# Earlier start of the first-layer own-row products in the quick path, with PSUM banks 6 and 7 and their handshakes rearranged

A Trainium2 kernel in raw Bass, reviewed for correctness before it was run.

## The reference

~~~python
import numpy as np
import jax
import jax.numpy as jnp
def _softmax(x, axis=-1):
    return jax.nn.softmax(x, axis=axis)
def _gelu(x):
    return jax.nn.gelu(x, approximate=True)
def _silu(x):
    return jax.nn.silu(x)
def _sigmoid(x):
    return jax.nn.sigmoid(x)
def _layernorm(x, axis=-1, eps=1e-05):
    m = jnp.mean(x, axis=axis, keepdims=True)
    v = jnp.var(x, axis=axis, keepdims=True)
    return (x - m) / jnp.sqrt(v + eps)
def _scatter_add(tgt, idx, src, axis=0):
    return tgt.at[idx].add(src)
def _segment_sum(src, seg, n):
    return jax.ops.segment_sum(src, seg, n)
kernel_name = 'mk_gnn_resnorm_d2_gnn_r32_d7d7f8'
def setup_inputs(seed: int=0):
    np.random.seed(seed)
    _w = jnp.asarray
    def _rec_inputs():
        import jax
        import jax.numpy as jnp
        _gk = jax.random.key(seed)
        x = -0.0002117 + 1 * jax.random.normal(jax.random.fold_in(_gk, 1), (3125, 256), jnp.float32)
        src = jax.random.randint(jax.random.fold_in(_gk, 2), (50000,), 0, 3125, jnp.int32)
        dst = jax.random.randint(jax.random.fold_in(_gk, 3), (50000,), 0, 3125, jnp.int32)
        _o = jnp.argsort(dst, stable=True)
        src = src[_o]
        dst = dst[_o]
        return (x, src, dst)
    x, src, dst = _rec_inputs()
    def _L0_gnn_setup():
        import jax, jax.numpy as jnp
        import numpy as np
        N = 3125
        E = 100000
        IN_DIM = 256
        def _edge_vals(rows):
            deg = jnp.zeros((N,), dtype=jnp.float32).at[rows].add(1.0)
            deg = jnp.where(deg == 0, 1.0, deg)
            return 1.0 / deg[rows]
        def _layer(x, rows, cols, vals, W, b):
            neigh = jax.ops.segment_sum(vals[:, None] * x[cols], rows, num_segments=N)
            cat = jnp.concatenate([x, neigh], axis=1)
            return jax.nn.relu(cat @ W.T + b)
        key = jax.random.key(seed)
        k1, k2, k3, k4, k5 = jax.random.split(key, 5)
        features = jax.random.normal(k1, (N, IN_DIM), dtype=jnp.float32)
        rows = jax.random.randint(k2, (E,), 0, N, dtype=jnp.int64)
        cols = jax.random.randint(k3, (E,), 0, N, dtype=jnp.int64)
        s0 = 1.0 / np.sqrt(2 * IN_DIM)
        W0 = jax.random.normal(k4, (256, 2 * IN_DIM), dtype=jnp.float32) * s0
        b0 = jnp.zeros((256,), dtype=jnp.float32)
        s1 = 1.0 / np.sqrt(2 * 256)
        W1 = jax.random.normal(k5, (256, 2 * 256), dtype=jnp.float32) * s1
        b1 = jnp.zeros((256,), dtype=jnp.float32)
        return {'features': features, 'rows': rows, 'cols': cols, 'W0': W0, 'b0': b0, 'W1': W1, 'b1': b1}
    _L0_gnn_all = _L0_gnn_setup()
    _L0_gnn_in = {k: v for k, v in _L0_gnn_all.items() if k in ('W0', 'b0', 'W1', 'b1')}
    del _L0_gnn_all
    def _L1_gnn_setup():
        import jax, jax.numpy as jnp
        import numpy as np
        N = 3125
        E = 50000
        IN_FEATS = 256
        OUT_FEATS = 256
        MAXK = 32
        def _maxk(x, k):
            _, idx = jax.lax.top_k(x, k)
            rows = jnp.arange(x.shape[0])[:, None]
            mask = jnp.zeros_like(x).at[rows, idx].set(1.0)
            return x * mask
        key = jax.random.key(seed)
        k1, k2, k3, k4, k5 = jax.random.split(key, 5)
        feat = jax.random.normal(k1, (N, IN_FEATS), dtype=jnp.float32)
        W_self = jax.random.normal(k2, (IN_FEATS, OUT_FEATS), dtype=jnp.float32) * (1.0 / np.sqrt(IN_FEATS))
        W_neigh = jax.random.normal(k3, (IN_FEATS, OUT_FEATS), dtype=jnp.float32) * (1.0 / np.sqrt(IN_FEATS))
        src = jax.random.randint(k4, (E,), 0, N, dtype=jnp.int64)
        dst = jax.random.randint(k5, (E,), 0, N, dtype=jnp.int64)
        return {'feat': feat, 'W_self': W_self, 'W_neigh': W_neigh, 'src': src, 'dst': dst}
    _L1_gnn_all = _L1_gnn_setup()
    _L1_gnn_in = {k: v for k, v in _L1_gnn_all.items() if k in ('W_self', 'W_neigh')}
    del _L1_gnn_all
    return {'x': x, 'src': src, 'dst': dst, 'L0_gnn_W0': _L0_gnn_in['W0'], 'L0_gnn_b0': _L0_gnn_in['b0'], 'L0_gnn_W1': _L0_gnn_in['W1'], 'L0_gnn_b1': _L0_gnn_in['b1'], 'L1_gnn_W_self': _L1_gnn_in['W_self'], 'L1_gnn_W_neigh': _L1_gnn_in['W_neigh']}
def reference(x, src, dst, L0_gnn_W0, L0_gnn_b0, L0_gnn_W1, L0_gnn_b1, L1_gnn_W_self, L1_gnn_W_neigh):
    import jax
    import jax.numpy as jnp
    def _L0_gnn_ref(features, rows, cols, W0, b0, W1, b1):
        import jax, jax.numpy as jnp
        import numpy as np
        N = 3125
        E = 100000
        IN_DIM = 256
        def _edge_vals(rows):
            deg = jnp.zeros((N,), dtype=jnp.float32).at[rows].add(1.0)
            deg = jnp.where(deg == 0, 1.0, deg)
            return 1.0 / deg[rows]
        def _layer(x, rows, cols, vals, W, b):
            neigh = jax.ops.segment_sum(vals[:, None] * x[cols], rows, num_segments=N)
            cat = jnp.concatenate([x, neigh], axis=1)
            return jax.nn.relu(cat @ W.T + b)
        vals = _edge_vals(rows)
        x = _layer(features, rows, cols, vals, W0, b0)
        x = _layer(x, rows, cols, vals, W1, b1)
        return x
    def _L1_gnn_ref(feat, W_self, W_neigh, src, dst):
        import jax, jax.numpy as jnp
        import numpy as np
        N = 3125
        E = 50000
        IN_FEATS = 256
        OUT_FEATS = 256
        MAXK = 32
        def _maxk(x, k):
            _, idx = jax.lax.top_k(x, k)
            rows = jnp.arange(x.shape[0])[:, None]
            mask = jnp.zeros_like(x).at[rows, idx].set(1.0)
            return x * mask
        n = feat.shape[0]
        h_self = feat @ W_self
        h_neigh = feat @ W_neigh
        h_sparse = _maxk(h_neigh, MAXK)
        msg = h_sparse[src]
        summed = jax.ops.segment_sum(msg, dst, num_segments=n)
        deg = jax.ops.segment_sum(jnp.ones((src.shape[0],), dtype=feat.dtype), dst, num_segments=n)
        neigh = summed / jnp.maximum(deg, 1.0)[:, None]
        return h_self + neigh
    x = _layernorm(x + _L0_gnn_ref(x, src, dst, L0_gnn_W0, L0_gnn_b0, L0_gnn_W1, L0_gnn_b1), axis=-1)
    x = _layernorm(x + _L1_gnn_ref(x, L1_gnn_W_self, L1_gnn_W_neigh, src, dst), axis=-1)
    return x
_drawn_inputs = setup_inputs
def setup_inputs(seed=0):
    import zlib
    import numpy as np
    out = dict(_drawn_inputs(seed))
    spreads = {'L0_gnn_b0': (0.0, 0.1), 'L0_gnn_b1': (0.0, 0.1)}
    factors = {}
    for name, (base, spread) in spreads.items():
        noise = np.random.default_rng([zlib.crc32(name.encode()), seed]).standard_normal(out[name].shape)
        drawn = base * np.exp(spread * noise) if base else spread * noise
        out[name] = jnp.asarray(drawn.astype(out[name].dtype))
    for name, factor in factors.items():
        out[name] = (out[name] * factor).astype(out[name].dtype)
    return out
~~~

## The kernel before

This version passed the check below.

Parts that the change does not touch are left out, as marked.

~~~python
from contextlib import ExitStack
import concourse.bass as bass
from concourse import mybir
N, E, F = 3125, 50000, 256
P = 125
NT = N // P
CH = E // P
PARTS = ((0, 112), (112, P))
BOTH = 16 * len(PARTS)
SLAB = N + 3
G = 4
W = 25
WT = P // W
NW = N // W
QW = 5
QKEY = NT * QW
QN = N // QW
QJ = 2
QS = P
SETS = [(0, 7), (7, 13), (13, 19), (19, 25)]
FILLS = len(SETS)
EW = 5 * P
EWP = EW + 3
XC = [0, 7, 13, 19, 25]
PICKS = [(0, 125), (125, QN)]
TWOS = (8, 12, 16, 20)
OWN = {t: [] for t in range(4)}
for _t in range(4, NT):
    _n = sum(map(len, OWN.values()))
    OWN[_t] = [_n, _n + 1] if _t in TWOS else [_n]
PACK = 128
KEEP = {0: 4, 1: 2, 2: 2, 3: 2}
KEY = NT * W
B0W = 13
EQ, EG = 4, CH // 4
YS = 2.0 ** 10
NSC = 8
NST = 16
PC = P + 1
REG = NT * PC
HELD = 8
CR = 6
ZG = 5
MAXK = 32
TINY = 2.0 ** -16
EPS = 1e-5
NEG = -3.0e38
ROUND = 12582912.0
TG = [4, 8, 5, 8]
TG0 = [0, 4, 12, 17]
DG = [(0, 9), (9, 17), (17, 25)]
F32, F16, I32, U16 = mybir.dt.float32, mybir.dt.float16, mybir.dt.int32, mybir.dt.uint16
ALU = mybir.AluOpType
ACT = mybir.ActivationFunctionType
X = mybir.AxisListType.X
ds = bass.ds
def gnn(nc, x, src, dst, w0, b0, w1, b1, wself, wneigh, out):
    ctx = ExitStack()
    with ctx:
        sem_names = set()
        def sem(name):
            assert name not in sem_names
            sem_names.add(name)
            return ctx.enter_context(nc.semaphore(name))
# ... lines 65 to 81 left out
        ones16 = keep("ones16", [P, 1], F16)
        scales = keep("scales", [128, 2 * NSC], F32)
        unscale = keep("unscale", [128, 8], F32)
        rdeg = [keep(f"rdeg{l}", [P, NT], F32) for l in range(2)]
# ... lines 86 to 88 left out
        epsy = keep("epsy", [P, 1], F32)
        xs32 = xs[:, :, :].bitcast(F32)
        shared_at = keep.at
        bld = Arena(shared_at, nc.sbuf_usable_end)
# ... lines 93 to 106 left out
        xstage = bld("xstage", [P, F], F32)
        own = bld("own", [P, 2, 2 * F], F32)
        x_junk = own[:, :, :].bitcast(F16).rearrange("p a f -> p (a f)")
        slab = [bld(f"slab{i}", [P, SLAB], F16) for i in range(2)]
        slab3 = [t[:, 0:N].rearrange("p (b d) -> p b d", d=P) for t in slab]
# ... lines 112 to 117 left out
        w_parts = [held[3 + l]("w_parts%d" % l, [128, 2, 2, 2 * F], F16) for l in range(2)]
        onesf = held[5]("onesf", [1, 128], F32)
        identf = held[5]("identf", [128, 128], F32)
        bcol = held[5]("bcol", [128, 2], F32)
        stat = held[5]("stat", [128, NST], F32)
        stat_r = held[5]("stat_r", [NST, 2], F32)
        sv = held[5]("sv", [1, 2, NST], F32)
        sparse_sum = held[5]("sparse_sum", [1, 1], F32)
        bound = held[5]("bound", [1, NSC], F32)
        bound2 = held[5]("bound2", [1, NSC], F32)
        svi = held[5]("svi", [1, 8], I32)
        sbits = held[5]("sbits", [1, 8], I32)
# ... lines 130 to 200 left out
        c_dram = nc.dram_tensor("c_dram", (NT, P, N), F16).ap()
        wparts_dram = nc.dram_tensor("wparts_dram", (2, 128, 8 * F), F16).ap()
        own_dram = nc.dram_tensor("own_dram", (NT, P, F), F32).ap()
        own1_dram = nc.dram_tensor("own1_dram", (NT, P, F), F32).ap()
        z_dram = nc.dram_tensor("z_dram", (NT, P, F), F32).ap()
        x_t = x.rearrange("(t p) f -> t p f", p=P)
        out_t = out.rearrange("(t p) f -> t p f", p=P)
        pair = [ctx.enter_context(nc.psum_tensor(f"pair{i}", [128, 8, 128], F32)) for i in range(2)]
        both = [t[:, :, :].rearrange("p (b w) c -> p b (w c)", b=2) for t in pair]
        bank = [pair[i // 2][:, 4 * (i % 2):4 * (i % 2) + 4, :].rearrange("p w c -> p (w c)") for i in range(4)]
        bank += [ctx.enter_context(nc.psum_tensor(f"bank{i}", [128, 512], F32)) for i in range(4, 8)]
# ... lines 212 to 272 left out
        def _(sp):
            def load_edges(j, e, first, more):
                by_row = e.rearrange("(p c) -> p c", c=EQ * P)
                sp.dma_start(edges_i[:, j, 0:EQ * P], by_row).then_inc(first, 16)
                sp.dma_start(edges_i[0:EG - 1, j, EQ * P:EW], by_row[1:EG, 0:P]).then_inc(more, 16)
                sp.dma_start(edges_i[EG - 1:EG, j, EQ * P:EW], by_row[0:1, 0:P]).then_inc(more, 16)
# ... lines 279 to 294 left out
            def store_own(t):
                sp.wait_ge(own_copied, t + 2)
                sp.dma_start(own_dram[t], own[:, t % 2, 0:F]).then_inc(own_stored[t % 2], 16)
            for t in range(NT - 1):
                for o in OWN[t]:
# ... lines 300 to 388 left out
        def _(pool):
# ... lines 390 to 399 left out
            nc.gpsimd.memset(shift128[:, :], float(PACK)).then_inc(const_ready, 1)
            nc.gpsimd.memset(identf[:, :], 0.0).then_inc(pool_step, 1)
            nc.gpsimd.memset(ident16[:, :], 0.0).then_inc(pool_step, 1)
            pool.wait_ge(pool_step, 2)
            nc.gpsimd.memset(identx[:, :], 0.0).then_inc(pool_step, 1)
            pool.wait_ge(pool_step, 3)
            for m, n in ((identf, 128), (ident16, PC), (identx, P)):
                nc.gpsimd.affine_select(out=m[:, :], in_=m[:, :], compare_op=ALU.not_equal, fill=1.0, base=0,
                                        pattern=[[-1, n]], channel_multiplier=1).then_inc(const_ready, 1)
            nc.gpsimd.memset(stat[:, :], 0.0).then_inc(const_ready, 1)
            nc.gpsimd.iota(iota128[:, :], [[1, 128]], base=0, channel_multiplier=0,
                           allow_small_or_imprecise_dtypes=True).then_inc(const_ready, 1)
# ... lines 412 to 414 left out
            for i in range(2):
                nc.gpsimd.memset(slab[i][:, N:SLAB], 0.0).then_inc(const_ready, 1)
            nc.gpsimd.memset(onesf[:, :], 1.0).then_inc(const_ready, 1)
            nc.gpsimd.memset(onesq[:, :], 1.0).then_inc(const_ready, 1)
            nc.gpsimd.iota(iota16[:, :], [[1, KEY]], base=0, channel_multiplier=0,
# ... lines 420 to 430 left out
            for c in range(2):
                w_eye = ws_nat[:, c, c * 128:(c + 1) * 128]
                nc.gpsimd.tensor_tensor(w_eye, w_eye, identf[:, :], ALU.add).then_inc(eye_added, 1)
            steps = [3]
            def step(ins):
# ... lines 436 to 438 left out
            def split_a0(t):
                pool.wait_ge(own_copied, t + 2)
                a0 = own[:, t % 2, F:2 * F]
                nc.gpsimd.tensor_copy(xs[:, t, 0:F], a0).then_inc(a0_hi, 1)
# ... lines 443 to 477 left out
        NCONST = 23
        @block.vector
        def _(dve):
# ... lines 481 to 543 left out
            for l in range(2):
                for h in range(2):
                    at = 6 + 2 * l + h
                    v.tensor_reduce(stat[:, at:at + 1], w_nat[:, l, h, :], X, ALU.add, apply_absolute_value=True).then_inc(w_sums, 1)
            unpack(0)
            dve.wait_ge(const_ready, NCONST)
# ... lines 550 to 566 left out
            def general_table():
# ... lines 568 to 580 left out
                v.engine_nop().then_inc(edge_keys, 2)
                step(v.tensor_reduce(wlim[:, 1, :], hi_f[:, 1], X, ALU.max))
                step(v.tensor_reduce(wlim[:, 0, :], hi_f[:, 1], X, ALU.min))
                for j in range(2):
                    for g in range(EQ):
                        last = v.tensor_scalar(wdiag[:, j, g, :], identf[0:EG, 0:EG], wlim[:, j, g:g + 1], None, ALU.mult)
                last.then_inc(diag_ready, 1)
                dve.wait_ge(keys_t, 1)
# ... lines 589 to 597 left out
                step(v.tensor_tensor(cover4[:, :], cover2[:, :], inc_f[:, :], ALU.mult))
                step(v.tensor_reduce(lim[:, 0:1], cover3[:, :], X, ALU.max))
                step(v.tensor_reduce(lim[:, 1:2], cover4[:, :], X, ALU.max))
                step(v.tensor_scalar(lim[:, 2:3], lim[:, 0:1], -1.0, float(CH), ALU.mult, ALU.add))
                step(v.tensor_tensor(lim[:, 3:4], lim[:, 1:2], lim[:, 2:3], ALU.subtract))
                step(v.tensor_scalar(lim[:, 4:5], lim[:, 3:4], 1.0 / G, (G - 1.0) / G + 0.5 / G - 0.5, ALU.mult, ALU.add))
                step(v.tensor_scalar(lim[:, 5:6], lim[:, 4:5], ROUND, -ROUND, ALU.add, ALU.add))
                v.tensor_scalar(lim[:, 6:7], lim[:, 5:6], 1.0, None, ALU.max).then_inc(win_lims, 1)
                dve.wait_ge(rows_t, 1)
                step(v.memset(rows[:, :, :], 0.0))
# ... lines 608 to 610 left out
                step(v.tensor_tensor_scan(rows[:, 1, 1:NW + 1], rows[:, 3, 0:NW], rows[:, 2, 0:NW], 0.0, ALU.mult, ALU.add))
                v.tensor_copy(table[:, :, :], rows[:, 0:2, :]).then_inc(table_ready, 1)
            def largest_x(c):
                dve.wait_ge(x_loaded[c], BOTH)
                v.tensor_reduce(stat[0:P, c:c + 1], xs32[:, XC[c]:XC[c + 1], :].rearrange("p t f -> p (t f)"), X, ALU.max,
                                apply_absolute_value=True).then_inc(stat_ready, 1)
            def largest_w():
                dve.wait_ge(b_loaded, 16)
                v.tensor_reduce(stat[:, 14:16], bcol[:, :].rearrange("p (h o) -> p h o", o=1), X, ALU.max,
                                apply_absolute_value=True).then_inc(stat_ready, 1)
                dve.wait_ge(wn_loaded, 16)
                v.tensor_reduce(stat[:, 12:14], wn_nat[:, :, :], X, ALU.max, apply_absolute_value=True
                                ).then_inc(stat_ready, 1)
                dve.wait_ge(eye_added, 2)
                v.tensor_reduce(stat[:, 10:12], ws_nat[:, :, :], X, ALU.max, apply_absolute_value=True
                                ).then_inc(stat_ready, 1)
            def bound_rows():
                dve.wait_ge(stat_psum, 1)
                v.tensor_reduce(stat_r[:, 0:1], bank[6][0:NST, 0:128], X, ALU.max).then_inc(stat_red, 1)
                v.tensor_reduce(stat_r[:, 1:2], bank[6][0:NST, 0:128], X, ALU.add).then_inc(stat_red, 1)
            def bounds():
                count = [0]
                def step(ins):
                    count[0] += 1
                    ins.then_inc(bound_step, 1)
                    dve.wait_ge(bound_step, count[0])
                dve.wait_ge(stat_row, 1)
                step(v.tensor_copy(sv[:, :, :], bank[6][0:1, 0:2 * NST].rearrange("p (a b) -> p a b", a=2)))
                step(v.tensor_scalar(sv[:, 0, 0:3].bitcast(I32), sv[:, 0, 0:3].bitcast(I32), 0.5, float((127 << 22) + (16 << 23)),
                                     ALU.mult, ALU.add))
                step(v.tensor_tensor(bound[:, :], sv[:, 0, 0::2], sv[:, 0, 1::2], ALU.max))
                step(v.tensor_tensor(bound[:, 0:1], bound[:, 0:1], bound[:, 1:2], ALU.max))
                step(v.scalar_tensor_tensor(bound[:, 1:2], bound[:, 0:1], bound[:, 3:4], bound[:, 7:8], ALU.mult, ALU.add))
                step(v.tensor_tensor(bound[:, 7:8], bound[:, 1:2], bound[:, 4:5], ALU.mult))
                step(v.tensor_tensor(sparse_sum[:, :], sv[:, 1, 12:13], sv[:, 1, 13:14], ALU.add))
                step(v.tensor_scalar(bound[:, 2:3], sparse_sum[:, :], 1.01 * F ** 0.5, None, ALU.mult))
                step(v.tensor_scalar(bound[:, 5:6], bound[:, 5:6], 1.0, None, ALU.add))
                step(v.tensor_scalar(bound2[:, :], bound[:, :], 1e-13, None, ALU.max))
                step(v.tensor_scalar(svi[:, 0:NSC], bound2[:, :].bitcast(I32), 0x7F800000, None, ALU.bitwise_and))
                step(v.tensor_scalar(sbits[:, 0:NSC], svi[:, 0:NSC], -1.0, float(268 << 23), ALU.mult, ALU.add))
                step(v.tensor_copy(srow[:, 0:NSC], sbits[:, 0:NSC].bitcast(F32)))
                v.tensor_scalar(srow[:, NSC:2 * NSC], svi[:, 0:NSC].bitcast(F32), 2.0 ** -14, None, ALU.mult).then_inc(scale_row, 1)
            def scales_out():
                dve.wait_ge(scale_psum, 1)
                v.tensor_copy(scales[:, :], bank[6][:, 32:32 + 2 * NSC]).then_inc(scale_ready, 1)
                dve.wait_ge(scale_ready, 1)
                v.tensor_tensor(unscale[:, 0:2], scales[:, NSC:NSC + 2], scales[:, NSC + 3:NSC + 5], ALU.mult
                                ).then_inc(unscale_ready, 1)
                v.tensor_scalar(unscale[:, 2:4], scales[:, NSC + 5:NSC + 7], 1.0 / YS, None, ALU.mult
                                ).then_inc(unscale_ready, 1)
                dve.wait_ge(unscale_ready, 2)
                v.tensor_tensor(unscale[:, 4:6], unscale[:, 0:2], scales[:, 1:NSC:6], ALU.mult).then_inc(unscale_ready, 1)
                v.tensor_tensor(unscale[:, 6:7], unscale[:, 3:4], scales[:, 2:3], ALU.mult).then_inc(unscale_ready, 1)
            def w_low(i):
                dve.wait_ge(w_hi, i + 1)
                hi, lo, w, by = halves(i)
                v.scalar_tensor_tensor(lo, w, by, hi, ALU.mult, ALU.subtract).then_inc(w_split, 1)
            def tr_copy(t, g):
                dve.wait_ge(tr_done, 4 * t + g + 1)
                v.tensor_copy(ct[:, TG0[g]:TG0[g] + TG[g], t, :], tr16[1][0:P, 0:TG[g], 0:PC]).then_inc(tr_free[1], 1)
            def general_hots(w):
                first = dve.value_load(table[0:1, 0, ds(w, 1)], min_val=0, max_val=CH)
                g0 = dve.value_load(table[0:1, 1, ds(w, 1)], min_val=0, max_val=NW * CH)
                g1 = dve.value_load(table[0:1, 1, ds(w + 1, 1)], min_val=0, max_val=NW * CH)
                off = woff[:, ds(w, 1)]
                with dve.Fori(g0, g1) as j:
                    chunk = nc.s_assert_within((j - g0) * G + first, 0, CH,
                                               skip_runtime_bounds_check_because="groups cover whole chunks up to the padding")
                    for k in range(G):
# ... lines 680 to 739 left out
            with dve.If(total < E):
# ... lines 741 to 751 left out
                with dve.Fori(1, NT) as t:
                    for u in range(WT):
                        general_hots(t * WT + u)
                        if u == 1:
                            v.tensor_copy(xstage[:, :], xs32[:, ds(t - 1, 1), :].rearrange("p o f -> p (o f)")).then_inc(own_staged, 1)
                first_trees()
            def invert(T):
# ... lines 759 to 779 left out
            for T in range(NT):
# ... lines 781 to 783 left out
                v.scalar_tensor_tensor(part[T % 2][:, F:2 * F], t2[T % 2][:, :], 0.0, part[T % 2][:, 0:F],
                                       ALU.max, ALU.subtract).then_inc(lo_ready, 1)
                if T + 1 < NT:
                    invert(T + 1)
# ... lines 788 to 816 left out
            for T in range(NT):
# ... lines 818 to 827 left out
                dve.wait_ge(t2_ready, NT + T + 1)
                v.scalar_tensor_tensor(t[:, :], t[:, :], 0.0, x_in[b][:, :], ALU.max, ALU.add).then_inc(x_read, 1)
                if K >= 0:
                    largest(K, 1)
# ... lines 832 to 867 left out
        def _(act):
# ... lines 869 to 887 left out
            def weights_out(l, h):
                act.wait_ge(wt_psum, 2 * l + h + 1)
                b = bank[6 + h]
                a.activation(w_t[l][:, :, h * 128:(h + 1) * 128],
                             b[:, :].rearrange("p (c o) -> p c o", c=4), ACT.Copy).then_inc(wt_copied, 1)
            def slots_out(k):
                lo, hi = PICKS[k]
# ... lines 895 to 904 left out
            def square_x(c):
# ... lines 906 to 908 left out
                n = (XC[c + 1] - XC[c]) * F
                a.activation(x_junk[:, 0:n], xs32[:, XC[c]:XC[c + 1], :].rearrange("p t f -> p (t f)"), ACT.Square, scale=TINY,
                             accum_out=stat[0:P, c:c + 1]).then_inc(squared, 1)
            def quick_copy(t, f):
                act.wait_ge(win_done, FILLS * t + f + 1)
                if f == 0 and t > 1:
                    act.wait_ge(slab_stored[t % 2], BOTH * (t // 2))
                lo, hi = SETS[f]
# ... lines 917 to 949 left out
            def tr_copy(t, g):
                act.wait_ge(tr_done, 4 * t + g + 1)
                a.activation(ct[:, TG0[g]:TG0[g] + TG[g], ds(t, 1), :].rearrange("p b o s -> p (b o) s"),
                             tr16[g % 2][0:P, 0:TG[g], 0:PC], ACT.Copy).then_inc(tr_free[g % 2], 1)
            def own_t(t):
                act.wait_ge(own_tp, t + 1)
                a.activation(x_t32[:, :, :], xp, ACT.Copy).then_inc(own_tcopied, 1)
            def own_copy(t, par, m):
                act.wait_ge(own_done, t + 1)
                act.wait_ge(own_stored[par], 16 * m + 16)
                act.wait_ge(a0_split, t + 1)
                a.activation(own[:, par, :], bank[6][0:P, :], ACT.Copy, scale=scales[0:P, 1:2]).then_inc(own_copied, 1)
            def ready_for_own():
                act.wait_ge(unscale_ready, 4)
                act.sem_inc(own_copied, 1)
                for i in range(2):
                    act.sem_inc(own_stored[i], 16)
            def w_high(i):
                act.wait_ge(eye_added, 2)
                hi, _, w, by = halves(i)
                a.activation(hi, w, ACT.Copy, scale=by).then_inc(w_hi, 1)
            def quick_copies():
                quick_copy(0, FILLS - 1)
                square_x(2)
                for t in range(1, NT):
                    if t == HELD:
                        act.wait_ge(w_stored, 32)
                    own = OWN[t]
                    quick_copy(t, 0)
                    if t == 4:
                        ready_for_own()
                    tr_copy(t - 1, 0)
                    quick_copy(t, 1)
                    if own:
                        own_copy(own[0], own[0] % 2, own[0] // 2)
                    if own and own[0] + 1 < NT:
                        own_t(own[0] + 1)
                    if 3 < t < 6:
                        w_high(2 * t - 8)
                    quick_copy(t, 2)
                    tr_copy(t - 1, 2)
                    if 3 < t < 6:
                        w_high(2 * t - 7)
                    quick_copy(t, 3)
                    if t == 3:
                        own_t(0)
                    if len(own) > 1:
                        own_copy(own[1], own[1] % 2, own[1] // 2)
                        if own[1] + 1 < NT:
                            own_t(own[1] + 1)
                for g in (0, 2):
                    tr_copy(NT - 1, g)
            def copies():
                for u in range(WT):
                    win_copy(0, 0, u)
                ready_for_own()
                for i in range(4):
                    w_high(i)
                for m0, m1 in ((0, HELD // 2), (HELD // 2, NT // 2)):
                    if m0:
                        act.wait_ge(w_stored, 32)
                    with act.Fori(m0, m1) as m:
                        t = m * 2 + 1
                        for par, tt in ((1, t), (0, t + 1)):
                            for u in range(WT):
# ... lines 1015 to 1017 left out
                                if u == 1:
                                    own_t(tt - 1)
                                if u == 4:
                                    own_copy(tt - 1, 1 - par, m)
                for g in range(4):
                    tr_copy(NT - 1, g)
# ... lines 1024 to 1027 left out
            with act.If(total < E):
# ... lines 1029 to 1031 left out
                copies()
                own_t(NT - 1)
                own_copy(NT - 1, 0, NT // 2)
            def tr_out(i):
                act.wait_ge(tp_done, i + 1)
# ... lines 1037 to 1123 left out
            for T in range(NT):
                act.wait_ge(var3, T + 1)
                a.activation(sd[T % 2][:, 0:1], mv[T % 2][:, 1:2], ACT.Sqrt, bias=epsb[:, :]).then_inc(sd3, 1)
        @block.tensor
        def _(pe):
            mm = nc.tensor.matmul
            def keep_clock(b, n):
                for _i in range(n):
                    mm(b[:, :], warm[:, 0:128], warm[:, 128:640], start=True, stop=True, skip_group_check=True)
            pe.wait_ge(warm_ready, 1)
            keep_clock(bank[3], 14)
            for g in range(EQ):
                pe.wait_ge(before_ready, g + 1)
                for out, lo, hi in ((bank[0], 0, 4 * P), (bank[1], 4 * P, QN)):
                    last = mm(out[0:EG, 0:hi - lo], ones_h[:, :], before[:, g, lo:hi], start=g == 0, stop=g == EQ - 1,
                              skip_group_check=True)
                    if g == EQ - 1:
                        last.then_inc(firsts_b, 1)
            def weights_t(l, h):
                for c in range(4):
                    last = nc.tensor.transpose(bank[6 + h][:, c * 128:(c + 1) * 128],
                                               w_nat[:, l, h, c * 128:(c + 1) * 128], identf[:, :])
                last.then_inc(wt_psum, 1)
            keep_clock(bank[3], 8)
            pe.wait_ge(w_loaded, 32)
            pe.wait_ge(const_ready, 7)
# ... lines 1150 to 1152 left out
            pe.wait_ge(const_ready, 5)
            keep_clock(bank[3], 4)
            for k, (lo, hi) in enumerate(PICKS):
                for blk in range(2):
                    out = both[1][:, blk, 0:hi - lo] if k else bank[4][:, blk * hi:(blk + 1) * hi]
                    mm(out, ones_row[:, :], minus_row[:, lo:hi], start=True, stop=False, skip_group_check=True)
                    for g in range(EQ):
                        if k == 0 and blk == 0:
                            pe.wait_ge(pick_ready, g + 1)
                            pe.wait_ge(pieces_ready, 2)
                        at = (g + blk) * P
                        for n, m in enumerate((quint, piece[:, 0], piece[:, 1])):
                            last = mm(out, m[:, at:at + 128], pick[:, g, lo:hi],
                                      start=False, stop=g == EQ - 1 and n == 2, skip_group_check=True)
                        if k:
                            keep_clock(bank[7], 1)
                last.then_inc(picked, 1)
                if k == 0:
                    pe.wait_ge(wt_copied, 2)
            def fill(t, f):
                n = FILLS * t + f
# ... lines 1174 to 1182 left out
                for u in range(SETS[f][1] - SETS[f][0]):
                    last = mm(pair[f % 2][:, u, 0:QKEY], hots[f][:, u, 0, :], hots[f][:, u, 1, 1:QKEY + 1], start=True, stop=True,
                              skip_group_check=True)
                last.then_inc(win_done, 1)
            pe.wait_ge(wt_copied, 2)
            for f in range(FILLS):
                fill(0, f)
                if f < FILLS - 1:
                    keep_clock(bank[7], KEEP[0])
            for h in range(2):
                weights_t(1, h)
            pe.wait_ge(count_ready, 2)
            pe.wait_ge(const_ready, NCONST)
            for k in range(2):
                last = mm(bank[5][0:1, 0:1], hits[:, k:k + 1], onesq[:, 0:1], start=k == 0, stop=k == 1)
            last.then_inc(counted, 1)
            def general_table():
                pe.wait_ge(edge_keys, 2)
                for j, (m, b) in enumerate(((srcp, bank[0]), (key, bank[1]))):
                    for g in range(EQ):
                        last = nc.tensor.transpose(b[0:P, g * EG:(g + 1) * EG], m[:, g, :], identf[0:EG, 0:EG])
                last.then_inc(keys_t, 1)
                pe.wait_ge(diag_ready, 1)
                for j in range(2):
                    for g in range(EQ):
                        last = mm(bank[2 + j][0:P, g * EG:(g + 1) * EG], onesq[0:EG, :], wdiag[:, j, g, :],
                                  start=True, stop=True)
                last.then_inc(lims_b, 1)
                pe.wait_ge(win_lims, 1)
                mm(bank[4][0:1, 0:P], lim[:, 2:3], identf[0:P, 0:P], start=True, stop=True)
                mm(bank[4][0:1, 128:128 + P], lim[:, 6:7], identf[0:P, 0:P], start=True, stop=True).then_inc(rows_t, 1)
                pe.wait_ge(table_ready, 1)
            def bounds_t():
                pe.wait_ge(squared, 3)
                pe.wait_ge(stat_ready, 4)
                pe.wait_ge(w_sums, 4)
                pe.wait_ge(wt_copied, 4)
                nc.tensor.transpose(bank[6][0:NST, 0:128], stat[:, :], identf[:, :]).then_inc(stat_psum, 1)
            def bounds_row():
                pe.wait_ge(stat_red, 2)
                mm(bank[6][0:1, 0:NST], stat_r[:, 0:1], identf[0:NST, 0:NST], start=True, stop=True)
                mm(bank[6][0:1, NST:2 * NST], stat_r[:, 1:2], identf[0:NST, 0:NST], start=True, stop=True).then_inc(stat_row, 1)
            def scales_b():
                pe.wait_ge(scale_row, 1)
                mm(bank[6][:, 32:32 + 2 * NSC], onesf[:, :], srow[:, :], start=True, stop=True).then_inc(scale_psum, 1)
            pe.wait_ge(matched_ready, 1)
            pe.sem_inc(jobs_done, G)
            def job(q, k, start, stop):
                pe_kw = dict(start=start, stop=stop, skip_group_check=True)
                mm(bank[2 * q][0:P, 0:B0W * W], src_hot[k][:, 0:P], key_hot[k][:, 0:B0W * W], **pe_kw)
                mm(bank[2 * q + 1][0:P, 0:(NT - B0W) * W], src_hot[k][:, 0:P], key_hot[k][:, B0W * W:KEY], **pe_kw
                   ).then_inc(jobs_done, 1)
            def window(t, par, u):
                w = t * WT + u
                q = (par + u) % 2
                g0 = pe.value_load(table[0:1, 1, ds(w, 1)], min_val=0, max_val=NW * CH)
                g1 = pe.value_load(table[0:1, 1, ds(w + 1, 1)], min_val=0, max_val=NW * CH)
                pe.wait_ge(win_free, w + 1)
                for k in range(G):
                    pe.wait_ge(hot_ready, g0 * G + k + 1)
                    job(q, k, k == 0, False)
                with pe.If(g0 + 1 < g1):
                    with pe.Fori(g0 + 1, g1) as j:
                        for k in range(G):
                            pe.wait_ge(hot_ready, j * G + k + 1)
                            job(q, k, False, False)
            def transposes(t, par, g):
                pe.wait_ge(slab_ready, t + 1)
                pe.wait_ge(tr_free[g % 2], 2 * t + g // 2 + 1)
                for i in range(TG[g]):
                    last = nc.tensor.transpose(tr16[g % 2][:, i, 0:P],
                                               slab[par][:, (TG0[g] + i) * P:(TG0[g] + i) * P + 128], ident16[:, 0:P])
                last.then_inc(tr_done, 1)
            def in_parts(out, lhs, w, halves=(0, 1)):
                for h in halves:
                    for k, (pt, q) in enumerate(((0, 0), (0, 1), (1, 0))):
                        last = mm(out, lhs(2 * pt + h), w[:, h, q, :], start=h == 0 and k == 0, stop=h == 1 and k == 2,
                                  skip_group_check=True)
                return last
            def turn(out, parts, done):
                for c in range(4):
                    last = mm(out[:, c, :], parts[:, c * 128:(c + 1) * 128], ident16[:, 0:P], start=True, stop=True)
                last.then_inc(done, 1)
            def own_transposes(t, rows_):
                for h in range(2):
                    last = nc.tensor.transpose(xp[:, h, :], rows_[:, h * 128:(h + 1) * 128], identx[:, :])
                last.then_inc(own_tp, 1)
            def own_staged_transposes(t):
                pe.wait_ge(own_staged, t + 1)
                own_transposes(t, xstage)
            def own_product(t, h):
                if h == 0:
                    pe.wait_ge(own_tcopied, t + 1)
                    pe.wait_ge(own_copied, t + 1)
                    pe.wait_ge(wt_copied, 2)
                last = mm(bank[6][0:P, :].rearrange("p (a f) -> p a f", a=2), x_t32[:, h, :], w0_t[:, h::2, :], start=h == 0, stop=h == 1,
                          skip_group_check=True)
                if h == 1:
                    last.then_inc(own_done, 1)
            def windows():
                for u in range(WT):
                    window(0, 0, u)
                pe.wait_ge(tr_cleared, 4)
                with pe.Fori(0, NT // 2) as m:
                    t = m * 2 + 1
                    for par, tt in ((1, t), (0, t + 1)):
                        for u in range(WT):
                            window(tt, par, u)
                            if u < 4:
                                transposes(tt - 1, 1 - par, u)
                            if u == 1:
                                own_staged_transposes(tt - 1)
                            if u >= 3:
                                own_product(tt - 1, u - 3)
            def fills():
                pe.wait_ge(tr_cleared, 2)
                pe.wait_ge(wt_copied, 4)
                for t in range(1, NT):
                    par = (t - 1) % 2
                    own = OWN[t]
                    fill(t, 0)
                    if t == 2:
                        bounds_t()
                    if t in KEEP:
                        keep_clock(bank[7], KEEP[t])
                    if own:
                        own_product(own[0], 0)
                    transposes(t - 1, par, 0)
                    fill(t, 1)
                    if t == 3:
                        scales_b()
                    if t in KEEP:
                        keep_clock(bank[7], KEEP[t])
                    if own:
                        own_product(own[0], 1)
                    transposes(t - 1, par, 1)
                    if own and own[0] + 1 < NT:
                        own_transposes(own[0] + 1, xs32[:, own[0] + 1, :])
                    fill(t, 2)
                    if t == 2:
                        bounds_row()
                    if t in KEEP:
                        keep_clock(bank[7], KEEP[t])
                    transposes(t - 1, par, 2)
                    if len(own) > 1:
                        own_product(own[1], 0)
                    fill(t, 3)
                    if t in KEEP:
                        keep_clock(bank[7], KEEP[t])
                    if len(own) > 1:
                        own_product(own[1], 1)
                        if own[1] + 1 < NT:
                            own_transposes(own[1] + 1, xs32[:, own[1] + 1, :])
                    transposes(t - 1, par, 3)
                    if t == 3:
                        own_transposes(0, xs32[:, 0, :])
                for g in range(4):
                    transposes(NT - 1, 0, g)
            def block_of(T, t):
                return region[T][:, t * PC:t * PC + (128 if t < NT - 1 else P)]
            def aggregate(l, T, t0, t1):
                k = l * NT + T
                if t0 == 0 and k > 2:
                    pe.wait_ge(t2_ready, k - 2)
                for t in range(t0, t1):
                    lhs = block_of(T, t)
                    ins = mm(agg[k % 3][0:lhs.shape[1], :], lhs, parts[l][:, t, :], start=t == 0, stop=t == NT - 1,
                             skip_group_check=True)
                if t1 == NT:
                    ins.then_inc(agg_done, 1)
            def turn_h(T):
                pe.wait_ge(lo_ready, T + 1)
                if T > 1:
                    pe.wait_ge(tp_copied, T - 1)
# ... lines 1357 to 1370 left out
            def degrees(T):
                pe.wait_ge(deg_split, T + 1)
                if T:
                    pe.wait_ge(deg_ready, T)
                mm(bank[7][0:P, T:T + 1], deg16[T % 2][:, 0, 0:P], ones16[:, :], start=True, stop=False, skip_group_check=True)
                mm(bank[7][0:P, T:T + 1], deg16[T % 2][:, 1, 0:P], ones16[:, :], start=False, stop=True, skip_group_check=True
                   ).then_inc(deg_done, 1)
            def layer_start():
# ... lines 1379 to 1392 left out
            with pe.If(total < E):
# ... lines 1394 to 1399 left out
                transposes(NT - 1, 0, 0)
                own_transposes(NT - 1, xs32[:, NT - 1, :])
                transposes(NT - 1, 0, 1)
                transposes(NT - 1, 0, 2)
                transposes(NT - 1, 0, 3)
                own_product(NT - 1, 0)
                own_product(NT - 1, 1)
                layer_start()
            degrees(0)
# ... lines 1409 to 1478 left out
_INS = ["x", "src", "dst", "L0_gnn_W0", "L0_gnn_b0", "L0_gnn_W1", "L0_gnn_b1", "L1_gnn_W_self", "L1_gnn_W_neigh"]
def kernel(**inputs):
# ... lines 1481 to 1486 left out
    for name in _INS:
        a = _np.ascontiguousarray(inputs[name])
        arrays[f"in_{name}_dram"] = a
        args.append(nc.dram_tensor(f"in_{name}_dram", a.shape, _mybir.dt.from_np(a.dtype), kind="ExternalInput").ap())
    out = nc.dram_tensor("out_dram", (N, F), _mybir.dt.float32, kind="ExternalOutput").ap()
# ... lines 1492 to 1495 left out
~~~

## The change

The change starts the own-row products one window sooner, so that `OWN` begins at window 3 and needs three double windows instead of four. Block 0 of x is transposed and copied out in window 1, and its product runs in window 3 before the scales are known, because the scale is applied only at copy-out. To free bank 6 for that product, the bound and scale computation moves to columns 256 to 431 of bank 7. The clock-keeping matmuls of windows 1 and 2 move from bank 7 to bank 6.

~~~diff
--- before.py
+++ after.py
@@ -22,15 +22,15 @@
 EW = 5 * P
 EWP = EW + 3
 XC = [0, 7, 13, 19, 25]
 PICKS = [(0, 125), (125, QN)]
-TWOS = (8, 12, 16, 20)
-OWN = {t: [] for t in range(4)}
-for _t in range(4, NT):
+TWOS = (8, 13, 18)
+OWN = {t: [] for t in range(3)}
+for _t in range(3, NT):
     _n = sum(map(len, OWN.values()))
     OWN[_t] = [_n, _n + 1] if _t in TWOS else [_n]
 PACK = 128
-KEEP = {0: 4, 1: 2, 2: 2, 3: 2}
+KEEP = {0: 4, 1: 2, 2: 2}
 KEY = NT * W
 B0W = 13
 EQ, EG = 4, CH // 4
 YS = 2.0 ** 10
@@ -625,18 +625,18 @@
                 v.tensor_reduce(stat[:, 10:12], ws_nat[:, :, :], X, ALU.max, apply_absolute_value=True
                                 ).then_inc(stat_ready, 1)
             def bound_rows():
                 dve.wait_ge(stat_psum, 1)
-                v.tensor_reduce(stat_r[:, 0:1], bank[6][0:NST, 0:128], X, ALU.max).then_inc(stat_red, 1)
-                v.tensor_reduce(stat_r[:, 1:2], bank[6][0:NST, 0:128], X, ALU.add).then_inc(stat_red, 1)
+                v.tensor_reduce(stat_r[:, 0:1], bank[7][0:NST, 256:384], X, ALU.max).then_inc(stat_red, 1)
+                v.tensor_reduce(stat_r[:, 1:2], bank[7][0:NST, 256:384], X, ALU.add).then_inc(stat_red, 1)
             def bounds():
                 count = [0]
                 def step(ins):
                     count[0] += 1
                     ins.then_inc(bound_step, 1)
                     dve.wait_ge(bound_step, count[0])
                 dve.wait_ge(stat_row, 1)
-                step(v.tensor_copy(sv[:, :, :], bank[6][0:1, 0:2 * NST].rearrange("p (a b) -> p a b", a=2)))
+                step(v.tensor_copy(sv[:, :, :], bank[7][0:1, 384:384 + 2 * NST].rearrange("p (a b) -> p a b", a=2)))
                 step(v.tensor_scalar(sv[:, 0, 0:3].bitcast(I32), sv[:, 0, 0:3].bitcast(I32), 0.5, float((127 << 22) + (16 << 23)),
                                      ALU.mult, ALU.add))
                 step(v.tensor_tensor(bound[:, :], sv[:, 0, 0::2], sv[:, 0, 1::2], ALU.max))
                 step(v.tensor_tensor(bound[:, 0:1], bound[:, 0:1], bound[:, 1:2], ALU.max))
@@ -651,9 +651,9 @@
                 step(v.tensor_copy(srow[:, 0:NSC], sbits[:, 0:NSC].bitcast(F32)))
                 v.tensor_scalar(srow[:, NSC:2 * NSC], svi[:, 0:NSC].bitcast(F32), 2.0 ** -14, None, ALU.mult).then_inc(scale_row, 1)
             def scales_out():
                 dve.wait_ge(scale_psum, 1)
-                v.tensor_copy(scales[:, :], bank[6][:, 32:32 + 2 * NSC]).then_inc(scale_ready, 1)
+                v.tensor_copy(scales[:, :], bank[7][:, 416:416 + 2 * NSC]).then_inc(scale_ready, 1)
                 dve.wait_ge(scale_ready, 1)
                 v.tensor_tensor(unscale[:, 0:2], scales[:, NSC:NSC + 2], scales[:, NSC + 3:NSC + 5], ALU.mult
                                 ).then_inc(unscale_ready, 1)
                 v.tensor_scalar(unscale[:, 2:4], scales[:, NSC + 5:NSC + 7], 1.0 / YS, None, ALU.mult
@@ -975,25 +975,27 @@
                     if t == HELD:
                         act.wait_ge(w_stored, 32)
                     own = OWN[t]
                     quick_copy(t, 0)
-                    if t == 4:
-                        ready_for_own()
                     tr_copy(t - 1, 0)
                     quick_copy(t, 1)
-                    if own:
+                    if own and t > 3:
                         own_copy(own[0], own[0] % 2, own[0] // 2)
-                    if own and own[0] + 1 < NT:
+                    if t > 3 and own[0] + 1 < NT:
                         own_t(own[0] + 1)
                     if 3 < t < 6:
                         w_high(2 * t - 8)
                     quick_copy(t, 2)
                     tr_copy(t - 1, 2)
                     if 3 < t < 6:
                         w_high(2 * t - 7)
+                    if t == 1:
+                        own_t(0)
                     quick_copy(t, 3)
                     if t == 3:
-                        own_t(0)
+                        ready_for_own()
+                        own_copy(0, 0, 0)
+                        own_t(1)
                     if len(own) > 1:
                         own_copy(own[1], own[1] % 2, own[1] // 2)
                         if own[1] + 1 < NT:
                             own_t(own[1] + 1)
@@ -1216,16 +1218,16 @@
                 pe.wait_ge(squared, 3)
                 pe.wait_ge(stat_ready, 4)
                 pe.wait_ge(w_sums, 4)
                 pe.wait_ge(wt_copied, 4)
-                nc.tensor.transpose(bank[6][0:NST, 0:128], stat[:, :], identf[:, :]).then_inc(stat_psum, 1)
+                nc.tensor.transpose(bank[7][0:NST, 256:384], stat[:, :], identf[:, :]).then_inc(stat_psum, 1)
             def bounds_row():
                 pe.wait_ge(stat_red, 2)
-                mm(bank[6][0:1, 0:NST], stat_r[:, 0:1], identf[0:NST, 0:NST], start=True, stop=True)
-                mm(bank[6][0:1, NST:2 * NST], stat_r[:, 1:2], identf[0:NST, 0:NST], start=True, stop=True).then_inc(stat_row, 1)
+                mm(bank[7][0:1, 384:384 + NST], stat_r[:, 0:1], identf[0:NST, 0:NST], start=True, stop=True)
+                mm(bank[7][0:1, 384 + NST:384 + 2 * NST], stat_r[:, 1:2], identf[0:NST, 0:NST], start=True, stop=True).then_inc(stat_row, 1)
             def scales_b():
                 pe.wait_ge(scale_row, 1)
-                mm(bank[6][:, 32:32 + 2 * NSC], onesf[:, :], srow[:, :], start=True, stop=True).then_inc(scale_psum, 1)
+                mm(bank[7][:, 416:416 + 2 * NSC], onesf[:, :], srow[:, :], start=True, stop=True).then_inc(scale_psum, 1)
             pe.wait_ge(matched_ready, 1)
             pe.sem_inc(jobs_done, G)
             def job(q, k, start, stop):
                 pe_kw = dict(start=start, stop=stop, skip_group_check=True)
@@ -1269,13 +1271,14 @@
                 last.then_inc(own_tp, 1)
             def own_staged_transposes(t):
                 pe.wait_ge(own_staged, t + 1)
                 own_transposes(t, xstage)
-            def own_product(t, h):
+            def own_product(t, h, first=False):
                 if h == 0:
                     pe.wait_ge(own_tcopied, t + 1)
-                    pe.wait_ge(own_copied, t + 1)
-                    pe.wait_ge(wt_copied, 2)
+                    if not first:
+                        pe.wait_ge(own_copied, t + 1)
+                    pe.wait_ge(wt_copied, 4)
                 last = mm(bank[6][0:P, :].rearrange("p (a f) -> p a f", a=2), x_t32[:, h, :], w0_t[:, h::2, :], start=h == 0, stop=h == 1,
                           skip_group_check=True)
                 if h == 1:
                     last.then_inc(own_done, 1)
@@ -1301,42 +1304,46 @@
                     par = (t - 1) % 2
                     own = OWN[t]
                     fill(t, 0)
                     if t == 2:
+                        pe.wait_ge(own_tcopied, 1)
                         bounds_t()
                     if t in KEEP:
-                        keep_clock(bank[7], KEEP[t])
+                        keep_clock(bank[6], KEEP[t])
                     if own:
-                        own_product(own[0], 0)
+                        own_product(own[0], 0, own[0] == 0)
                     transposes(t - 1, par, 0)
                     fill(t, 1)
                     if t == 3:
                         scales_b()
                     if t in KEEP:
-                        keep_clock(bank[7], KEEP[t])
+                        keep_clock(bank[6], KEEP[t])
                     if own:
                         own_product(own[0], 1)
                     transposes(t - 1, par, 1)
-                    if own and own[0] + 1 < NT:
+                    if t == 1:
+                        own_transposes(0, xs32[:, 0, :])
+                    if t > 3 and own[0] + 1 < NT:
                         own_transposes(own[0] + 1, xs32[:, own[0] + 1, :])
                     fill(t, 2)
                     if t == 2:
                         bounds_row()
                     if t in KEEP:
-                        keep_clock(bank[7], KEEP[t])
+                        keep_clock(bank[6], KEEP[t])
                     transposes(t - 1, par, 2)
                     if len(own) > 1:
                         own_product(own[1], 0)
                     fill(t, 3)
                     if t in KEEP:
-                        keep_clock(bank[7], KEEP[t])
+                        keep_clock(bank[6], KEEP[t])
                     if len(own) > 1:
                         own_product(own[1], 1)
                         if own[1] + 1 < NT:
                             own_transposes(own[1] + 1, xs32[:, own[1] + 1, :])
                     transposes(t - 1, par, 3)
                     if t == 3:
-                        own_transposes(0, xs32[:, 0, :])
+                        pe.wait_ge(scale_ready, 1)
+                        own_transposes(1, xs32[:, 1, :])
                 for g in range(4):
                     transposes(NT - 1, 0, g)
             def block_of(T, t):
                 return region[T][:, t * PC:t * PC + (128 if t < NT - 1 else P)]
~~~

## The check

The check is the build for the chip, then a run in the instruction-level simulator with its race detector on. The run must end, and the outputs must be finite and agree with the reference within bounds. The ways it can end:

A. it passes
B. a data race: two accesses to the same memory (SBUF, PSUM or DRAM) that nothing orders, a PSUM bank conflict among them
C. a semaphore race: a wait that different increments can meet, or an increment or clear that is not ordered with a wait and can change what the wait sees
D. deadlock or hang: instructions wait on each other for ever, whether the build finds the cycle, the simulator stops, or the run times out
E. NaN or inf turns up in an output or on the way
F. wrong values: finite, but they differ from the reference by more than the check allows
G. a read of memory that was never written or still holds another tile's data, or an access out of bounds
H. the build refuses the kernel: no space, an operand or instruction that the hardware rules do not allow, or a check of the builder such as low-precision accumulation
I. the chip stops the program with an error

## The review, before the run

The left-out parts are read from how visible code uses them. `xp` appears to sit in bank 7, since banks 0–3, 4–5 and 6 are taken by windows, `tr16` and the own product.

**Schedule.** `OWN` covers windows 3 to 24 (22) plus three doubles, which makes 25 blocks. Window 8 holds [5, 6], window 13 [11, 12], window 18 [17, 18], and window 24 still holds [24]. Visible loops index `OWN[t][0]` without testing `own` only for t > 3, where it is never empty.

**Bank 7, in time order.**
- `weights_t(1, 1)` is read by ACT. `fills` opens with `pe.wait_ge(wt_copied, 4)`.
- `own_transposes(0, …)` in window 1 is read by `own_t(0)`. PE then does `pe.wait_ge(own_tcopied, 1)` before `bounds_t`.
- `bounds_t` writes 256:384, and DVE reads it. `bounds_row` waits `stat_red` 2.
- `bounds_row` writes 384:416. DVE copies it to `sv` and waits on that step. `scales_b` waits `scale_row`.
- `scales_b` writes 416:432. `scales_out` reads it and increments `scale_ready`. PE waits `scale_ready` 1 before `own_transposes(1, …)`.

The ordering covers the whole bank, so no collision remains even between disjoint columns. No clock-keeping matmul writes bank 7 after window 0.

**Bank 6.** `keep_clock(bank[6], …)` runs only in windows 1 and 2, after all weight copies. `KEEP` loses 3, so nothing clears the bank between the two halves of `own_product(0, …)`. The first half has `start=True`. DVE no longer reads this bank in these windows. Skipping `own_copied` for block 0 is therefore safe: the only earlier foreign readers are `weights_out(0, 0)` and `weights_out(1, 0)`, covered by `wt_copied` 4. Block 1 waits `own_copied` 2, which is the copy-out of block 0.

**The skipped wait is needed.** `ready_for_own` now follows `quick_copy(3, 3)`, which needs `fill(3, 3)`. PE would otherwise wait for ever at `own_product(0, 0)`.

**Deadlock.**
- `own_t(0)` on ACT needs only window-1 work up to `transposes(0, par, 2)`, so PE's wait in window 2 is met.
- At the end of window 3 PE waits for `scale_ready`, having issued `scales_b`, all fills of window 3 and all transposes of block 2. The old code already stopped PE for the scales after `fill(4, 0)`, so DVE could not depend on `transposes(3, …)`. Only a dependence on `fill(4, 0)` would be new, and that would need hots of window 5 built before `scales_out`, which is implausible.
- ACT then needs `unscale_ready` 4, `own_done` 1 and `own_tp` 2, all reachable.
- The copy of block 0 comes after `quick_copy(3, 3)`, the same place as a second block in a double window. SP and Pool already had to tolerate that.

**Input x.** The window-1 transpose reads `xs32[:, 0, :]` before `bounds_t`, which used to supply the order. It now follows `transposes(0, …)`, which wait for `slab_ready` 1. That appears to come from `quick_copy(0, 3)`, while `square_x(0)` with its x-load wait should be earlier on ACT. Only `square_x(2)` appears after that copy.

**Reuse.** `x_t32` is rewritten by `own_t(1)` after `own_copy(0)` has waited `own_done`. `own` doubles as `x_junk`, but `squared` reaches ACT through the scale chain and `unscale_ready`. Pool overwrites `xs` block 0 only after `own_copied` 2.

**Semaphores.** `own_stored[0]` reaches 16 only by `sem_inc`, because the first store waits `own_copied` 2. `scale_ready` has one increment.

**General path.** `own_staged` comes from DVE, presumably after `scales_out`, so bank 7 is ordered there too.

**Numerics.** Operands and accumulation order are unchanged.

**Least trusted place.** The early write of `x_t32` and early read of `xs32` in window 1 rest on left-out code: the placement of `x_t32`, and ACT's order before the branch.

Chances: A 87, B 4, C 1, D 4, E 0.5, F 1.5, G 1, H 0.5, I 0.5.

Forecast: A

## The result

The version passed the check. It also gave the right result on a Trainium2 chip.

## An earlier try

An earlier version of this change failed with a data race:

~~~text
PsumBankConflict: PSUM bank conflict (core 0): PE WRITE(bank7) and the earlier DVE READ(bank7) both use PSUM bank 7, partitions 0-31, and nothing orders them: the earlier instruction is DVE instruction #61 and engine PE is only synchronized with DVE instructions through #58. Two engines may not access one 2048-byte PSUM bank within the same 32-partition quadrant at the same time, reads included and whether or not their bytes overlap (here partitions 0-15 on DVE and 0-127 on PE): the bank is one single-ported RAM per partition and the hardware does not arbitrate. On trn2 the NEFF runs to completion and NRT reports TRAINIUM_NC_ERROR_TYPE_PSUM_COLLISION (NRT_EXEC_COMPLETED_WITH_ERR, code 1004), a colliding read can return corrupted data and a colliding Activation or DVE write is mostly dropped; measured for every pairing of a PE write, an Activation read or write and a DVE read or write in one block, clean across quadrants and across banks. Order the two with a semaphore wait, or put them on different banks. (neuron-cc's scheduler fences such pairs, in a pass concourse does not run; Tile serializes the accesses to each PSUM bank.)
[cut]
~~~

From that version to this one:

~~~diff
--- before.py
+++ after.py
@@ -974,32 +974,33 @@
                 for t in range(1, NT):
                     if t == HELD:
                         act.wait_ge(w_stored, 32)
                     own = OWN[t]
                     quick_copy(t, 0)
                     tr_copy(t - 1, 0)
                     quick_copy(t, 1)
                     if own and t > 3:
                         own_copy(own[0], own[0] % 2, own[0] // 2)
-                    if own and own[0] + 1 < NT:
+                    if t > 3 and own[0] + 1 < NT:
                         own_t(own[0] + 1)
                     if 3 < t < 6:
                         w_high(2 * t - 8)
                     quick_copy(t, 2)
                     tr_copy(t - 1, 2)
                     if 3 < t < 6:
                         w_high(2 * t - 7)
-                    if t == 2:
+                    if t == 1:
                         own_t(0)
                     quick_copy(t, 3)
                     if t == 3:
                         ready_for_own()
                         own_copy(0, 0, 0)
+                        own_t(1)
                     if len(own) > 1:
                         own_copy(own[1], own[1] % 2, own[1] // 2)
                         if own[1] + 1 < NT:
                             own_t(own[1] + 1)
                 for g in (0, 2):
                     tr_copy(NT - 1, g)
             def copies():
                 for u in range(WT):
                     win_copy(0, 0, u)
@@ -1298,51 +1299,56 @@
                                 own_product(tt - 1, u - 3)
             def fills():
                 pe.wait_ge(tr_cleared, 2)
                 pe.wait_ge(wt_copied, 4)
                 for t in range(1, NT):
                     par = (t - 1) % 2
                     own = OWN[t]
                     fill(t, 0)
                     if t == 2:
+                        pe.wait_ge(own_tcopied, 1)
                         bounds_t()
                     if t in KEEP:
                         keep_clock(bank[6], KEEP[t])
                     if own:
                         own_product(own[0], 0, own[0] == 0)
                     transposes(t - 1, par, 0)
                     fill(t, 1)
                     if t == 3:
                         scales_b()
                     if t in KEEP:
                         keep_clock(bank[6], KEEP[t])
                     if own:
                         own_product(own[0], 1)
                     transposes(t - 1, par, 1)
-                    if own and own[0] + 1 < NT:
+                    if t == 1:
+                        own_transposes(0, xs32[:, 0, :])
+                    if t > 3 and own[0] + 1 < NT:
                         own_transposes(own[0] + 1, xs32[:, own[0] + 1, :])
                     fill(t, 2)
                     if t == 2:
-                        own_transposes(0, xs32[:, 0, :])
                         bounds_row()
                     if t in KEEP:
                         keep_clock(bank[6], KEEP[t])
                     transposes(t - 1, par, 2)
                     if len(own) > 1:
                         own_product(own[1], 0)
                     fill(t, 3)
                     if t in KEEP:
                         keep_clock(bank[6], KEEP[t])
                     if len(own) > 1:
                         own_product(own[1], 1)
                         if own[1] + 1 < NT:
                             own_transposes(own[1] + 1, xs32[:, own[1] + 1, :])
                     transposes(t - 1, par, 3)
+                    if t == 3:
+                        pe.wait_ge(scale_ready, 1)
+                        own_transposes(1, xs32[:, 1, :])
                 for g in range(4):
                     transposes(NT - 1, 0, g)
             def block_of(T, t):
                 return region[T][:, t * PC:t * PC + (128 if t < NT - 1 else P)]
             def aggregate(l, T, t0, t1):
                 k = l * NT + T
                 if t0 == 0 and k > 2:
                     pe.wait_ge(t2_ready, k - 2)
                 for t in range(t0, t1):
~~~

## Which parts matter

Each of these was run through the same check:

- the change without its part at lines 629 to 655 (from `v.tensor_reduce(stat_r[:, 0:1], bank[6][0:NST, 0:128], X, ALU.max).the`) of the kernel before: failed with a data race ("PsumBankConflict: PSUM bank conflict (core 0): DVE READ(bank6) and the earlier PE WRITE(bank6) both use PSUM bank 6, partitions 0-31, and nothing orders them: the earlier instruction is PE instruction #219 and engine DVE is only synchronized with PE instructions through #217. Two engines may not access one 2048-byte PSUM bank within the same 32-partition quadrant at the same time, reads included and whether or not their bytes overlap (here partitions 0-127 on PE and 0-15 on DVE): the bank is one single-ported RAM per partition and the hardware does not a")
- the change without its part at lines 1220 to 1309 (from `nc.tensor.transpose(bank[6][0:NST, 0:128], stat[:, :], identf[:, :]).t`) of the kernel before: failed with a data race ("PsumBankConflict: PSUM bank conflict (core 0): PE WRITE(bank7) and the earlier Activation READ(bank7) both use PSUM bank 7, partitions 0-31, and nothing orders them: the earlier instruction is Activation instruction #29 and engine PE is only synchronized with Activation instructions through #27. Two engines may not access one 2048-byte PSUM bank within the same 32-partition quadrant at the same time, reads included and whether or not their bytes overlap (here partitions 0-127 on Activation and 0-127 on PE): the bank is one single-ported RAM per partition")
- the change without its part at lines 1325 to 1338 (from `keep_clock(bank[7], KEEP[t])`) of the kernel before: failed with a data race ("PsumBankConflict: PSUM bank conflict (core 0): Activation READ(bank7) and the earlier PE WRITE(bank7) both use PSUM bank 7, partitions 0-31, and nothing orders them: the earlier instruction is PE instruction #201 and engine Activation is only synchronized with PE instructions through #193. Two engines may not access one 2048-byte PSUM bank within the same 32-partition quadrant at the same time, reads included and whether or not their bytes overlap (here partitions 0-127 on PE and 0-127 on Activation): the bank is one single-ported RAM per partition and t")

## Why

The risk lies in PSUM banks 6 and 7, which three engines now share more tightly. The skill page "PSUM — Partial Sum Buffer" says accesses by two engines to one bank and quadrant collide whatever columns they use. Moving the statistics to columns 256 to 431 of bank 7 therefore separates nothing from `xp`; only semaphores do. The two failing runs with an Activation read of bank 7 on 128 partitions agree with `xp` being in that bank.

**Block 0 before the statistics.** PE writes `xp` in window 1, ACT reads it in `own_t(0)`, and PE runs `pe.wait_ge(own_tcopied, 1)` before `bounds_t()`. The earlier try instead put `own_transposes(0, …)` in window 2, between `bounds_t` and `bounds_row`. The wait that covers the reductions, `pe.wait_ge(stat_red, 2)`, is inside `bounds_row`, so it came one call too late. Its message fits: PE writes partitions 0-127 while DVE reads partitions 0-15, and `stat_r` reads `NST` = 16 rows.

**Inside the statistics.** Each PE write waits for the DVE read before it: `stat_red` 2 before `bounds_row`, then `scale_row` before `scales_b`. On the DVE side the copy to `sv` is a `step`, which waits for its own completion before the work that leads to `scale_row`.

**Block 1 after the scales.** `scales_out` reads bank 7 and increments `scale_ready`; PE runs `pe.wait_ge(scale_ready, 1)` before `own_transposes(1, …)`. The earlier try had no such wait, and neither had the run without lines 1325 to 1338, but the conflicts they report lie at earlier points, so this wait alone is not tested.

**Clock-keeping matmuls.** They move to bank 6 because bank 7 now holds live data in windows 1 and 2: first `xp`, then the statistics.
- Without the part at lines 1325 to 1338, the `keep_clock` calls after `fill(t, 2)` and `fill(t, 3)` stay on bank 7, and the end of window 3 keeps its old transposes of block 0 without the `scale_ready` wait. ACT's read then collides with a PE write that its waits do not cover. The pair after `fill(1, 3)` fits: before `own_t(0)`, ACT's `tr_copy(0, 2)` has waited for the third group of `transposes(0, …)`, and next on PE come the six matmuls of `fill(1, 3)` and two `keep_clock` matmuls, which is the distance from #193 to #201. The pair after `fill(1, 2)` is ordered before that read, but with `xp` in bank 7 it would overwrite it.
- Without the part at lines 1220 to 1309, PE's side of the statistics returns to bank 6, and the wait on `own_tcopied`, the first `keep_clock` move and the new form of `own_product` are gone together. A PE write to bank 7 meets an ACT read that PE has not waited for; the `keep_clock` of window 2 against `own_t(0)` fits.

**Both ends moved together.** Without the part at lines 629 to 655, DVE reads bank 6 while PE writes the statistics to bank 7. DVE is synchronised only through PE #217 and collides with #219. Two `keep_clock` matmuls on bank 6 follow the transpose in window 2, which fits that gap of two.

**Bank 6 for block 0.** `own_product(0, 0, True)` skips the `own_copied` wait. In the lines shown, no other engine reads bank 6 on the quick path between the weight copies, covered by `wt_copied` 4, and the copy-out of block 0. `KEEP` no longer has window 3, so no `keep_clock` clears the bank between the two halves of the product.

**Progress.** In code order `ready_for_own()` now stands after `quick_copy(3, 3)`, and that copy needs `fill(3, 3)`, which PE issues after `own_product(0, 0, …)`. Keeping the `own_copied` wait for block 0 would have closed a cycle; that variant is not run by itself (the run without lines 1220 to 1309 keeps the wait too, but is reported as a data race). The check of this version ended, so no cycle closed on the path it ran.

The evidence does not settle the `keep_clock` and transposes part at lines 1315 to 1320 of the kernel before, the new `KEEP`, or `wt_copied` 4 in `own_product` taken singly. Which matmul each instruction number names is inferred. What orders the early read of `xs32[:, 0, :]` and the early write of `x_t32` is in lines left out; only the clean run speaks for them.

## On a chip

The version gave the right result on a Trainium2 chip as well, but no run count or return status is shown. The skill page "PSUM — Partial Sum Buffer" says a bank collision ends with an error status and may corrupt reads near the overlap even without one, so one right result would not prove the ordering; that rests on the semaphore waits in the code and the race detector's clean pass.

## The review in hindsight

The forecast was right. The deciding step was listing the users of bank 7 in these windows in time order and naming the wait between each pair: `own_tcopied` 1, `stat_red` 2, `scale_row`, `scale_ready` 1. It applied the rule by bank, not by column. The earlier try broke that chain; the conflict its message shows is at the `stat_red` link.

Its sentence "No clock-keeping matmul writes bank 7 after window 0" is the condition that fails in the run without lines 1325 to 1338. Its guess that `xp` sits in bank 7 agrees with the tool messages. It also saw why block 0 must skip `own_copied`, by placing `ready_for_own` after `quick_copy(3, 3)`.

It called the early uses of `x_t32` and `xs32` the least trusted place, a fair caution because their ordering is left out above. Every failing run shown broke elsewhere, on the PSUM handshakes in banks 6 and 7.

## What to carry to other kernels

When work moves earlier into a PSUM bank that other steps use, list all users of the bank in program order and find the wait that covers each change of engine; separate columns do not help. A wait inside a helper protects nothing that the same engine issues before that wait, so a call placed just before the helper is not protected by it, as in the earlier try. Include filler matmuls whose results nobody reads, since they write the bank too. When a value changes bank, move its writer and its reader, and take the filler matmuls off the new bank, as one edit.
